# A change to a kernel

A Trainium2 kernel in raw Bass. Each change is traced through the code before it is run; then its result is given, and at the end why.

## The inputs

From the reference program:

~~~python
kernel_name = 'mk_vit_tower_d1_tok_img768_r4_e5d518'
~~~

The reference program's inputs, by name, type and shape:

~~~text
x: float32 [16, 2, 128, 128]
L0_tok_proj_w: float32 [192, 512]
L0_tok_proj_b: float32 [192]
L0_tok_pos_emb: float32 [1, 64, 192]
L0_attn_in_proj_w: float32 [768, 192]
L0_attn_conv_w: float32 [384, 1, 4]
L0_attn_conv_b: float32 [384]
L0_attn_x_proj_w: float32 [80, 384]
L0_attn_dt_proj_w: float32 [384, 48]
L0_attn_dt_proj_b: float32 [384]
L0_attn_A_log: float32 [384, 16]
L0_attn_D: float32 [384]
L0_attn_out_proj_w: float32 [192, 384]
L0_attn_alpha: float32 [384]
L0_attn_feature_gating: float32 [384]
L0_ffn_gate_w: float32 [8, 192]
L0_ffn_w1: float32 [8, 512, 192]
L0_ffn_w2: float32 [8, 192, 512]
L0_ffn_w3: float32 [8, 512, 192]
L0_ffn_ws1: float32 [512, 192]
L0_ffn_ws2: float32 [192, 512]
L0_ffn_ws3: float32 [512, 192]
~~~

## The kernel

This version passes the check below. Parts that the changes do not touch are left out, as marked.

~~~python
import numpy as np
import concourse.bass as bass
import concourse.mybir as mybir
from concourse.alu_op_type import AluOpType as ALU
from contextlib import ExitStack
F32 = mybir.dt.float32
F32R = mybir.dt.float32r
I32 = mybir.dt.int32
U32 = mybir.dt.uint32
ACT = mybir.ActivationFunctionType
AX = mybir.AxisListType
B, C_IN, IMG, PATCH = 16, 2, 128, 16
S = (IMG // PATCH) ** 2
D = 192
DA, DB = 128, D - 128
PD = C_IN * PATCH * PATCH
PK = PD // 128
T = B * S
TT = T // 128
G = 2
GT = T // G
GB = B // G
TPG = TT // G
I = 384
IC = I // 128
N = 16
R = 48
K = 4
NQ = 4
NB = N // NQ
PAIRS = TPG // 2
SLICES = NB * PAIRS
UNIT = 2 * NQ * 128
# ... lines 34 to 39 stand in the diff
SLOT_TILES = (2 * T + E * 127) // 128
TILES = TT + SLOT_TILES
ROW = 2 * DA + 4
FIRST_EXPERT, WEIGHT, TOKEN = 2 * DA, 2 * DA + 1, 2 * DA + 3
EPS = 1e-5
PARAMS = K + 1 + 1 + N + 1 + 1 + 1
P_CW, P_CB, P_DTB, P_A, P_D, P_ALPHA, P_FG = 0, K, K + 1, K + 2, K + 2 + N, K + 3 + N, K + 4 + N
def program(nc, xT_d, projT_d, projb_d, pos_d, inT_d, par_d, xpT_d, dtT_d, outT_d, gateT_d, w13T_d, w2T_d, out_d):
    ctx = ExitStack()
    with ctx:
# ... lines 50 to 55 left out
        STAGE = 3
        front_at = -(-nc.sbuf_base // 32) * 32
        sb("front_memory", [128, 3584])
        at = [front_at]
        def place(name, shape, dt=F32):
            size = -(-4 * int(np.prod(shape[1:])) // 32) * 32
            t = nc.alloc_sbuf_tensor_at(name, shape, dt, offset=at[0])
            at[0] += size
            return t
# ... lines 65 to 67 left out
        xpT = place("xpT", [128, IC, XP])
# ... lines 69 to 72 left out
        at[0] = front_at
        raw = place("raw", [128, STAGE, 2 * HID])
        W13 = 3 * 2 * HID
        LATE = 37376
# ... lines 77 to 93 stand in the diff
        xs_low = place("xs_low", [128, 2, 2, 128], F32R)
        ysb = place("ysb", [128, 2, D])
# ... lines 96 to 103 left out
        par = sb("par", [128, IC, PARAMS])
        negA = sb("negA", [128, IC, N])
        diagD = sb("diagD", [128, IC, 128])
        outT = sb("outT", [128, IC, D])
        gateTa = sb("gateTa", [DA, E])
        gateTb = sb("gateTb", [DB, E])
        ident = sb("ident", [128, 128])
        ones = sb("ones", [128, 128])
        before = sb("before", [128, 128])
# ... lines 113 to 116 left out
        h0 = sb("h0", [128, TT, D])
        xn = sb("xn", [128, TT, ROW])
        stats = sb("stats", [128, TT, 6])
        mv = sb("mv", [128, TT, 2])
        veps = sb("veps", [128, TT])
        rstd = sb("rstd", [128, TT])
        xnT = sb("xnT", [128, 2, T])
        ssm_at = -(-nc.sbuf_base // 32) * 32
        ssm = sb("ssm", [XP, G, GT])
        at[0] = ssm_at
        lg = place("lg", [128, TT, E])
# ... lines 128 to 146 left out
        sg = sb("sg", [128, G, IC, GT])
# ... lines 148 to 150 left out
        at[0] = sg_at
# ... lines 152 to 154 left out
        assert at[0] <= sg_at + 4 * G * IC * GT
# ... lines 156 to 162 stand in the diff
        ld_pos = sem("ld_pos")
# ... lines 164 to 169 left out
        low_ok = sem("low_ok")
        ident_ok = sem("ident_ok")
# ... lines 172 to 177 left out
        aggr_ok = sem("aggr_ok")
# ... lines 179 to 181 left out
        xn_tr = sem("xn_tr")
        xnT_ok = sem("xnT_ok")
        in_mm = sem("in_mm")
        pads_ok = sem("pads_ok")
        hidden_ok = sem("hidden_ok")
        conv_ok = sem("conv_ok")
        h_ok = sem("h_ok")
# ... lines 189 to 193 left out
        bt_ok = sem("bt_ok")
        diag_pool = sem("diag_pool")
        diag_act = sem("diag_act")
        uT_mm = sem("uT_mm")
        uT_ok = sem("uT_ok")
        dt_mm = sem("dt_mm")
        dt_lin = sem("dt_lin")
        lnp_ok = sem("lnp_ok")
        expA_ok = sem("expA_ok")
        negA_ok = sem("negA_ok")
        diag_ok = sem("diag_ok")
        dt_ok = sem("dt_ok")
        u_ok = sem("u_ok")
        starts_ok = sem("starts_ok")
        decay_ok = sem("decay_ok")
        dbu_mm = sem("dbu_mm")
        scan_ok = sem("scan_ok")
        cs_ok = sem("cs_ok")
        nsum_mm = sem("nsum_mm")
        yT_ok = sem("yT_ok")
        ysum_mm = sem("ysum_mm")
        yevac = sem("yevac")
        y_ok = sem("y_ok")
        op_mm = sem("op_mm")
        h1_ok = sem("h1_ok")
        zero_ok = sem("zero_ok")
        zero_st = sem("zero_st")
# ... lines 221 to 244 left out
        token_ok = sem("token_ok")
# ... lines 246 to 252 stand in the diff
        def of_unit(n):
            return n // (IC * SLICES), n // SLICES % IC, n % SLICES
        def unit_banks(n):
            return ps[:, 2 * (n % 2):2 * (n % 2) + 2, :]
# ... lines 257 to 269 stand in the diff
            act.wait_ge(raw_ld[v % STAGE], raw_count(v))
            act.activation(w13[:, e, 2 * half, :], raw[:, v % STAGE, :], ACT.Copy).then_inc(high_ok, 1)
        def raw_count(v):
            return 16 * sum(1 + HALVES[x][1] for x in range(v % STAGE, v + 1, STAGE))
        def low_part(eng, v):
            e, half = HALVES[v]
            eng.wait_ge(high_ok, v + 1)
            wait(eng, low_ok, v)
            rows = slice(DB * half, 128)
            eng.tensor_tensor(w13[rows, e, 1 + half, :], raw[rows, v % STAGE, :],
                              w13[rows, e, 2 * half, :].bitcast(F32), ALU.subtract).then_inc(low_ok, 1)
# ... lines 281 to 301 left out
        def _(sp):
# ... lines 303 to 306 left out
            def load_half(v):
                e, half = HALVES[v]
                wait(sp, low_ok, v - STAGE + 1)
                if half == 0:
                    sp.dma_start(raw[:, v % STAGE, :], w13T_d[e, 0:DA, :]).then_inc(raw_ld[v % STAGE], 16)
                else:
                    for rows in (slice(0, DB), slice(DB, 128)):
                        sp.dma_start(raw[rows, v % STAGE, :], w13T_d[e, DA:D, :]).then_inc(raw_ld[v % STAGE], 16)
# ... lines 315 to 332 left out
            sp.wait_ge(c_st[1], 16 * NB)
            for z in range(NB):
                load_c(1, z)
            sp.wait_ge(dt_mm, IC * G)
# ... lines 337 to 347 stand in the diff
                sp.dma_start(xs[:, r, :], rows_v[n][:, 0:2 * DA]).then_inc(xs_ld[r], 16)
# ... lines 349 to 366 stand in the diff
            load_rows(4, 0)
            with sp.Fori(0, (SLOT_TILES - 5) // 2) as j:
                for n in range(5, 7):
                    load_rows(j * 2 + n, n % 2)
            sp.wait_ge(sum_st, 16 * SLOT_TILES)
        def inverse_deviation(pool, chain, n):
            pool.wait_ge(aggr_ok, n + 1)
            sl = slice(TPG * (n % G), TPG * (n % G) + TPG)
            chain(pool.tensor_scalar(veps[:, sl], mv[:, sl, 1], EPS, 1.0, ALU.add, ALU.mult))
            pool.tensor_tensor(rstd[:, sl], veps[:, sl], neghalf[:, :], ALU.pow).then_inc(rstd_ok, 1)
# ... lines 377 to 384 left out
        def _(pool):
            link = [0]
            def chain(ins):
                link[0] += 1
                ins.then_inc(pool_c, 1)
                pool.wait_ge(pool_c, link[0])
# ... lines 391 to 400 left out
            pool.tensor_copy(xn[:, :, TOKEN], token_i[:, 0:TT]).then_inc(ids_ok, 1)
            chain(pool.memset(zeros[:, :, :], 0.0))
            pool.tensor_copy(zeros[:, :, TOKEN], token_i[:, TT:TT + 1].to_broadcast([128, 4])).then_inc(zero_ok, 1)
            pool.wait_ge(ident_ok, 2)
# ... lines 405 to 411 stand in the diff
                        diagB[:, s, q, :, :], ident[:, :].unsqueeze(1).to_broadcast([128, NQ, 128]),
                        bT[:, 0, 2 * a + q, NQ * z:NQ * (z + 1)].unsqueeze(2).to_broadcast([128, NQ, 128]), ALU.mult)
# ... lines 414 to 429 stand in the diff
            for t in range(TT):
                for k in range(2):
                    pool.indirect_dma_start(
                        out=rows_d, out_offset=bass.IndirectOffsetOnAxis(ap=pos_i[:, k, t:t + 1], axis=0),
                        in_=xn[:, t, :], in_offset=None).then_inc(scat_st, 16)
# ... lines 435 to 449 left out
                    add_result(bass.ds(j * 2 + n, 1), j * 2 + (n + TT), n % 2)
# ... lines 451 to 459 stand in the diff
        def _(act):
            link = [0]
            def chain(ins):
                link[0] += 1
                ins.then_inc(act_c, 1)
                act.wait_ge(act_c, link[0])
# ... lines 466 to 476 left out
            act.dma_start(gateTb[:, :], gateT_d[DA:D, :]).then_inc(ld_mid, 16)
            act.wait_ge(zero_ok, 1)
            for z in range(0, SLOT_TILES, 4):
                end = min(z + 4, SLOT_TILES)
                act.dma_start(rows_v[z:end].rearrange("s p d -> p s d"), zeros[:, 0:end - z, :]).then_inc(zero_st, 16)
# ... lines 482 to 488 stand in the diff
                if m < IC:
                    act.activation(hp[:, g, m, :, K - 1:],
                                   ps[:, PROJ_BANK[n], :].rearrange("p (b s) -> p b s", b=GB),
                                   ACT.Copy).then_inc(hidden_ok, 1)
                else:
                    act.activation(sg[:, g, m - IC, :], ps[:, PROJ_BANK[n], :],
                                   ACT.Copy if g else ACT.Silu).then_inc(hidden_ok, 1)
            def dt_linear(g, i):
                act.wait_ge(dt_mm, IC * g + i + 1)
                x = ps[:, FBANK if g else 1 + i, :]
                act.activation(dt[:, g, i, :], x, ACT.Identity, bias=par[:, i, P_DTB:P_DTB + 1])
# ... lines 500 to 511 stand in the diff
                z, a = s // PAIRS, s % PAIRS
                for q in range(2):
                    for n in range(NQ):
                        c = NQ * z + n
                        last = act.activation(diagB[:, s, q, n, :], ident[:, :], ACT.Copy,
                                              scale=bT[:, g, 2 * a + q, c:c + 1])
                last.then_inc(diag_act, 1)
            def decays_of(k):
                g, i, z = k // (IC * NB), k // NB % IC, k % NB
                act.wait_ge(dt_ok, IC * g + i + 1)
                if k >= DBUF:
                    act.wait_ge(scan_ok, PAIRS * (k - DBUF + 1))
                for n in range(NQ):
                    c = NQ * z + n
                    last = act.activation(
                        decays[:, k % DBUF, :, :, n, :].rearrange("p a q (b s) -> p (a q) b s", b=2)[:, :, :, 1:],
                        dt[:, g, i, :].rearrange("p (a b s) -> p a b s", a=TPG, b=2)[:, :, :, 1:], ACT.Exp,
                        scale=negA[:, i, c:c + 1])
                last.then_inc(decay_ok, 1)
            def y_transposed(z):
                act.wait_ge(nsum_mm, SLICES * (z + 1))
                if z >= 2:
                    act.wait_ge(ysum_mm, z - 1)
                act.activation(yT(z), summed_banks(z), ACT.Copy).then_inc(yT_ok, 1)
# ... lines 536 to 542 left out
            for i in range(IC):
                conv_silu(i)
                projected(IC + i)
# ... lines 546 to 570 stand in the diff
                    dt_linear(1, k - 6)
                if k == 8:
                    dt_softplus(1)
                if k == 11:
                    act.wait_ge(bt_ok, 2)
                if 11 <= k < 15:
# ... lines 577 to 599 stand in the diff
                    source = xnT[:, :, 128 * s:128 * (s + 1)]
# ... lines 601 to 603 left out
                act.activation(xs_high[:, r, :, :], source, ACT.Copy).then_inc(x_high_ok, 1)
            def silu(s, r):
                act.wait_ge(up_a, s + 1)
                wait(act, hm_ok, s - 1)
                act.activation(sa[:, r, :], ps[:, r, :], ACT.Silu).then_inc(sa_ok, 1)
            def h_copy(s, r):
                act.wait_ge(hm_tr, s + 1)
# ... lines 611 to 623 stand in the diff
        @block.vector
        def _(dve):
            link = [0]
            def chain(ins):
# ... lines 628 to 647 stand in the diff
                    dve.tensor_scalar(xn[:, t, 0:D], h0[:, t, :], mv[:, t, 0:1], rstd[:, t:t + 1],
                                      ALU.subtract, ALU.mult).then_inc(xn_ok, 1)
                if n >= G:
                    dve.wait_ge(xn_ok, TPG * (n + 1))
                    tiles = slice(TPG * (n % G), TPG * (n % G) + TPG)
                    dve.tensor_copy(xn[:, tiles, D:2 * DA], xn[:, tiles, DA:D]).then_inc(ends_ok, 1)
# ... lines 654 to 659 stand in the diff
            summed_rows(0, embedded, h0_ok)
            summed_rows(1, embedded, h0_ok, (0, 0))
# ... lines 662 to 669 left out
            def scan_coefficients(g):
                dve.wait_ge(xp_mm, g + 1)
                dve.tensor_copy(ssm[:, g, :], ps[0:XP, FBANK if g else 0, :]).then_inc(ssm_ok, 1)
            def b_columns(g):
                dve.wait_ge(bt_mm, g + 1)
                dve.tensor_copy(bT[:, g, :, :], ps[:, FBANK if g else 0, 0:TPG * N].rearrange("p (a n) -> p a n", a=TPG)
# ... lines 676 to 682 stand in the diff
                    ins = dve.scalar_tensor_tensor(out, hp[:, g, i, :, k:k + S], par[:, i, P_CW + k:P_CW + k + 1],
                                                   out, ALU.mult, ALU.add)
                    if k == K - 1:
# ... lines 686 to 716 stand in the diff
                if n >= SLOTS:
                    dve.wait_ge(nsum_mm, n - SLOTS + 1)
                dve.tensor_tensor_scan(
                    states[:, n % SLOTS, :], decays[:, n // PAIRS % DBUF, n % PAIRS, :, :, :].rearrange("p q n s -> p (q n s)"),
                    unit_banks(n).rearrange("p b n -> p (b n)"), 0.0, ALU.mult, ALU.add).then_inc(scan_ok, 1)
            def gated_sum(z):
                g, i = z // IC, z % IC
                dve.wait_ge(ysum_mm, z + 1)
                dve.wait_ge(hidden_ok, 4 * IC + 1 if g else 3 * IC)
                dve.tensor_tensor(sg[:, g, i, :], ps[:, YBANK, :], sg[:, g, i, :], ALU.mult).then_inc(yevac, 1)
# ... lines 727 to 757 stand in the diff
                dve.wait_ge(lexp_ok, 1)
                chain(dve.tensor_reduce(red[:, 1, :], sc[:, :, :], AX.X, ALU.add))
# ... lines 760 to 767 left out
            def one_hots():
# ... lines 769 to 780 left out
            def token_weights():
# ... lines 782 to 789 left out
            def tile_counts():
# ... lines 791 to 815 left out
            def slot_weights():
# ... lines 817 to 841 left out
            def result(s, r):
# ... lines 843 to 849 left out
                n = slice(s - TT, s - TT + 1) if isinstance(s, int) else bass.ds(s + -TT, 1)
# ... lines 851 to 859 stand in the diff
        @block.tensor
# ... lines 861 to 876 stand in the diff
            for t in range(TT):
                if t <= TPG:
# ... lines 879 to 889 left out
            def project(n):
                g, m = ORDER[n]
                if n in PROJ_FREE:
                    pe.wait_ge(hidden_ok, PROJ_FREE[n])
                pe.matmul(ps[:, PROJ_BANK[n], :], inTa[:, 128 * m:128 * (m + 1)], xnT[:, 0, GT * g:GT * (g + 1)],
                          start=True, stop=False)
                pe.matmul(ps[:, PROJ_BANK[n], :], inTb[:, 128 * m:128 * (m + 1)], xnT[0:DB, 1, GT * g:GT * (g + 1)],
# ... lines 897 to 906 stand in the diff
                pe.wait_ge(ssm_ok, g + 1)
                rows = slice(ROW_B, ROW_B + N)
                for q in range(TPG):
                    last = pe.transpose(ps[:, FBANK if g else 0, N * q:N * (q + 1)], ssm[rows, g, 128 * q:128 * (q + 1)],
                                        ident[rows, rows])
# ... lines 912 to 918 stand in the diff
                    pe.wait_ge(ssm_ok, 1)
                pe.matmul(ps[:, FBANK if g else 1 + i, :], dtT[:, 128 * i:128 * (i + 1)], ssm[0:R, g, :],
                          start=True, stop=True).then_inc(dt_mm, 1)
            def u_transposes(g, i):
# ... lines 923 to 932 stand in the diff
            pe.wait_ge(ld_par, 48)
# ... lines 934 to 941 left out
            coefficients(0)
# ... lines 943 to 952 stand in the diff
                    pe.wait_ge(bt_ok, 1)
# ... lines 954 to 956 left out
                if s == 0:
# ... lines 958 to 968 stand in the diff
                                     diagB[:, s, q, :, :].rearrange("p n t -> p (n t)"), start=True, stop=True)
                last.then_inc(dbu_mm, 1)
            def summed(n):
                z, s = n // SLICES, n % SLICES
                pe.wait_ge(cs_ok, n + 1)
                if s == 0:
# ... lines 975 to 981 stand in the diff
# ... lines 982 to 987 left out
            def skip_and_sum(z):
                g, i = z // IC, z % IC
                if z:
# ... lines 991 to 1015 stand in the diff
                    if n == 26:
                        pe.wait_ge(uT_ok, IC * G)
# ... lines 1018 to 1041 stand in the diff
            def x_transposes(s, r):
# ... lines 1043 to 1072 left out
                last.then_inc(hm_tr, 1)
# ... lines 1074 to 1094 stand in the diff
                    pe.matmul(o, ones[:, :], mcum[:, :, :].rearrange("p e t -> p (e t)"), start=True, stop=True)
# ... lines 1096 to 1140 left out
~~~

## The check

Each version is built for the chip and then run in the instruction-level simulator with its race detector on. The run must end, and the outputs must be finite and agree with the reference within bounds. A version can fail by a data race, a semaphore race, a deadlock, NaN or inf, wrong values, a read of memory that it has not written, or a refusal by the build. The simulator fills memory that was never written with NaN and refuses most reads of bytes that still belong to an earlier tile. The race detector takes semaphore waits and drains, with what follows from them, as order. Queue order serves between TensorE's matmuls and transposes, except in the row-tile case below; on another engine it does not order a compute instruction's write after an earlier compute instruction's read, whatever the distance. It also counts as data races, when nothing orders them, two engines on one PSUM bank and 32-partition quadrant, reads included; two matmuls from different row tiles of one tiling mode into one bank and quadrant; and two Pool instructions in which different Q7 cores both read or both write the same 16 partitions, the cores being counted from each operand's start partition. A wait on an engine's compute instruction covers its earlier compute instructions. Most reads of SBUF or PSUM bytes last written under another tensor's name are refused, padding included.

## Change 1, to the kernel above

~~~diff
--- before.py
+++ after.py
@@ -34,6 +34,7 @@
 UNITS = G * IC * SLICES
 ROW_B, ROW_C, XP = 64, 96, 112
 SLOTS, DBUF = 4, 3
+POOL_SLICES = 5
 E = 8
 HID = 512
 HC = HID // 128
@@ -77,17 +78,20 @@
         late_at = -(-nc.sbuf_base // 32) * 32
         sb("late_memory", [128, LATE])
         at[0] = late_at
-        dt = place("dt", [128, G, IC, GT])
-        uT = place("uT", [128, G, IC, GT])
+        steps_and_inputs = place("dt_uT", [128, G, 2, IC, GT])
+        dt, uT = (steps_and_inputs[:, :, n, :, :] for n in range(2))
         diagB = place("diagB", [128, SLICES, 2, NQ, 128])
         decays = place("decays", [128, DBUF, 2, 2, NQ, 128])
-        h = place("h", [128, G, IC, GT])
         states = place("states", [128, SLOTS, UNIT])
+        u = place("u", [128, IC, GT])
+        hid1 = place("hidden1", [128, IC, GT])
+        w13_end = at[0]
+        hid = [place("hidden0", [128, IC, GT]), hid1]
         c_all = place("c_all", [128, SLICES, UNIT])
-        u = place("u", [128, IC, GT])
         assert at[0] <= late_at + 4 * LATE
         at[0] = late_at
         w13 = place("w13", [128, E + 1, 3, 2 * HID], F32R)
+        assert at[0] == w13_end
         w2 = place("w2", [128, E + 1, HC * D])
         xs = place("xs", [128, 2, 2 * DA])
         xs_high = place("xs_high", [128, 2, 2, 128], F32R)
@@ -156,7 +160,7 @@
         xT = c_all[:, :, :].rearrange("p s n -> p (s n)")[:, 0:PK * T].rearrange("p (k t) -> p k t", k=PK)
         hp = states[:, :, :].rearrange("p r n -> p (r n)")[:, 0:G * IC * GB * (S + K - 1)].rearrange(
             "p (g i b s) -> p g i b s", g=G, i=IC, b=GB)
-        zeros = uT[:, :, :, :].rearrange("p g i n -> p (g i n)")[:, 0:4 * ROW].rearrange("p (s d) -> p s d", s=4)
+        zeros = uT[:, 1, :, :].rearrange("p i n -> p (i n)")[:, 0:4 * ROW].rearrange("p (s d) -> p s d", s=4)
         ps = ctx.enter_context(nc.psum_tensor("ps", [128, 8, 512], F32))
         ld_x = [sem(f"ld_x{n}") for n in range(TPG + 1)]
         ld_proj = sem("ld_proj")
@@ -246,7 +250,8 @@
         add_start = sem("add_start")
         spare_st = sem("spare_st")
         sum_st = sem("sum_st")
-        OBANK = (0, 7)
+        def with_output_bank(t):
+            return ps[:, FBANK, 256 * (t % 2):256 * (t % 2) + D]
         ORDER = [(0, 0), (0, 1), (0, 2), (1, 0), (1, 1), (1, 2), (0, 3), (0, 4), (0, 5), (1, 3), (1, 4), (1, 5)]
         PROJ_BANK = [4, 5, 6, 7, 4, 5, 5, 6, 7, 7, 7, 7]
         YBANK, FBANK = 6, 7
@@ -257,13 +262,13 @@
         def summed_banks(z):
             return ps[:, 4 + z % 2, :]
         def yT(z):
-            return xnT[:, z % 2, 0:GT]
+            return xnT[:, z % 2, GT * (z // IC):GT * (z // IC + 1)]
         rows_v = rows_d.rearrange("(s p) d -> s p d", p=128)
         sum_v = out_d.rearrange("(s p) d -> s p d", p=128)
         HALVES = [(e, half) for e in range(E + 1) for half in range(2)]
-        IN_DT, BEFORE_DOWN, BEFORE_SCATTER = 2, 6, 8
+        IN_DT, BEFORE_SCATTER = 2, 10
         def late_halves(s):
-            first = BEFORE_SCATTER + 2 * (s - 2)
+            first = BEFORE_SCATTER + 2 * (s - 3)
             return range(max(first, BEFORE_SCATTER), min(first + 2, len(HALVES)))
         def high_part(act, v):
             e, half = HALVES[v]
@@ -337,11 +342,18 @@
             sp.wait_ge(in_mm, 4 * IC)
             for v in range(STAGE):
                 load_half(v)
-            sp.wait_ge(cs_ok, UNITS)
-            for e in range(E + 1):
+            def load_w2(e):
                 sp.dma_start(w2[:, e, :].rearrange("p (c d) -> p c d", c=HC),
                              w2T_d[e].rearrange("(c p) d -> p c d", p=128)).then_inc(ld_w2 if e else ld_w2s, 16)
-            for v in range(STAGE, BEFORE_SCATTER + STAGE):
+            sp.wait_ge(ysum_mm, IC)
+            for e in range(2):
+                load_w2(e)
+            for v in range(STAGE, IN_DT + STAGE):
+                load_half(v)
+            sp.wait_ge(cs_ok, UNITS)
+            for e in range(2, E + 1):
+                load_w2(e)
+            for v in range(IN_DT + STAGE, IN_DT + STAGE + 3):
                 load_half(v)
             def load_rows(n, r):
                 wait(sp, xs_tr, n - 1)
@@ -349,18 +361,16 @@
             def store_shared(n):
                 sp.wait_ge(ysb_ok, n + 1)
                 sp.dma_start(sum_v[n], ysb[:, n % 2, :]).then_inc(y_st[n % 2], 16)
-            EARLY = TT // 2 + 1
+            EARLY = TT - 1
             for n in range(EARLY):
-                for v in late_halves(n + 1):
-                    if v + STAGE < len(HALVES):
-                        load_half(v + STAGE)
+                first = IN_DT + STAGE + 3 + 2 * n
+                for v in range(first, min(first + 2, len(HALVES))):
+                    load_half(v)
                 store_shared(n)
             sp.wait_ge(scat_st, 16 * 2 * TT)
             for n in range(2):
                 load_rows(n, n)
             sp.dma_start(info[:, :, :], rows_v[:, :, 2 * DA:].rearrange("s p d -> p s d")).then_inc(info_ld, 16)
-            for n in range(EARLY, TT - 1):
-                store_shared(n)
             for n in range(2, 4):
                 load_rows(n, n % 2)
             store_shared(TT - 1)
@@ -405,7 +415,7 @@
             for g in range(G):
                 inverse_deviation(pool, chain, g)
             pool.wait_ge(bt_ok, 1)
-            for s in range(SLICES // 2):
+            for s in range(POOL_SLICES):
                 z, a = s // PAIRS, s % PAIRS
                 for q in range(2):
                     ins = pool.tensor_tensor(
@@ -414,16 +424,22 @@
                 ins.then_inc(diag_pool, 1)
             for n in range(UNITS):
                 weighted(pool, n)
-                if n == 17:
-                    for i in range(IC):
-                        pool.wait_ge(dt_ok, IC + i + 1)
-                        pool.tensor_tensor(u[:, i, :], dt[:, 1, i, :], h[:, 1, i, :], ALU.mult).then_inc(u_ok, 1)
-            for v in range(BEFORE_DOWN):
+                if n in (17, 18, 19):
+                    i = n - 17
+                    pool.wait_ge(dt_ok, IC + i + 1)
+                    pool.tensor_tensor(u[:, i, :], dt[:, 1, i, :], hid[1][:, i, :], ALU.mult).then_inc(u_ok, 1)
+                if n in (36, 38):
+                    pool.wait_ge(cs_ok, n + 1)
+                    low_part(pool, (n - 36) // 2)
+                    pool.wait_ge(low_ok, (n - 34) // 2)
+                if n == 41:
+                    inverse_deviation(pool, chain, G)
+            pool.wait_ge(cs_ok, UNITS)
+            for v in range(IN_DT, IN_DT + 2):
                 low_part(pool, v)
-            pool.wait_ge(low_ok, BEFORE_DOWN)
-            for g in range(G):
-                inverse_deviation(pool, chain, G + g)
-            for v in range(BEFORE_DOWN, BEFORE_SCATTER):
+            pool.wait_ge(low_ok, IN_DT + 2)
+            inverse_deviation(pool, chain, G + 1)
+            for v in range(IN_DT + 2, BEFORE_SCATTER):
                 low_part(pool, v)
             pool.wait_ge(low_ok, BEFORE_SCATTER)
             pool.wait_ge(pos_ok, 1)
@@ -451,9 +467,9 @@
         def transposed_to_sbuf(act, n):
             g = n % G
             act.wait_ge(xn_tr, n + 1)
-            bank, end = (2, DB) if n < G else (4, 128)
-            act.activation(xnT[:, 0, g * GT:(g + 1) * GT], ps[:, bank, :], ACT.Copy).then_inc(xnT_ok, 1)
-            act.activation(xnT[0:end, 1, g * GT:(g + 1) * GT], ps[0:end, bank + 1, :], ACT.Copy).then_inc(xnT_ok, 1)
+            banks, end = ((2, 3), DB) if n < G else ((FBANK, 4), 128)
+            act.activation(xnT[:, 0, g * GT:(g + 1) * GT], ps[:, banks[0], :], ACT.Copy).then_inc(xnT_ok, 1)
+            act.activation(xnT[0:end, 1, g * GT:(g + 1) * GT], ps[0:end, banks[1], :], ACT.Copy).then_inc(xnT_ok, 1)
             if n >= G:
                 act.wait_ge(xnT_ok, 2 * (n + 1))
         @block.scalar
@@ -482,7 +498,7 @@
             act.dma_start(sum_v[TT], zeros[:, 0, 0:D]).then_inc(spare_st, 16)
             def conv_silu(i):
                 act.wait_ge(conv_ok, i + 1)
-                act.activation(h[:, 0, i, :], h[:, 0, i, :], ACT.Silu).then_inc(h_ok, 1)
+                act.activation(hid[0][:, i, :], hid[0][:, i, :], ACT.Silu).then_inc(h_ok, 1)
             def projected(n):
                 g, m = ORDER[n]
                 act.wait_ge(in_mm, n + 1)
@@ -500,12 +516,13 @@
                 act.activation(u[:, i, :], x, ACT.Abs, bias=par[:, i, P_DTB:P_DTB + 1]).then_inc(dt_lin, 1)
             def dt_softplus(g):
                 act.wait_ge(dt_lin, IC * (g + 1))
+                act.preload_act_table_set("natural_log_exp_and_others")
                 chain(act.activation(u[:, :, :], u[:, :, :], ACT.Exp, scale=-1.0))
                 for i in range(IC):
                     act.activation(u[:, i, :], u[:, i, :], ACT.Ln, bias=1.0).then_inc(lnp_ok, 1)
             def u_transposed(g, i):
                 act.wait_ge(uT_mm, IC * g + i + 1)
-                act.activation(uT[:, g, i, :], ps[:, FBANK if g else 4, :], ACT.Copy).then_inc(uT_ok, 1)
+                act.activation(uT[:, g, i, :], ps[:, FBANK if g or i else 4, :], ACT.Copy).then_inc(uT_ok, 1)
             def diagonals(g, s):
                 if g:
                     act.wait_ge(dbu_mm, 2 * SLICES + s + 1)
@@ -546,25 +563,26 @@
             for i in range(IC):
                 dt_linear(0, i)
             dt_softplus(0)
-            act.wait_ge(zero_st, 16 * -(-SLOT_TILES // 4))
-            act.wait_ge(spare_st, 16)
+            act.wait_ge(bt_ok, 1)
+            diagonals(0, 5)
             act.wait_ge(negA_ok, 1)
             act.wait_ge(starts_ok, 1)
             u_transposed(0, 0)
             decays_of(0)
-            act.wait_ge(bt_ok, 1)
-            for k in range(1, G * IC * NB):
+            decays_of(1)
+            diagonals(0, 6)
+            decays_of(2)
+            diagonals(0, 7)
+            decays_of(3)
+            act.wait_ge(conv_ok, IC * G)
+            act.activation(hid[1][:, :, :], hid[1][:, :, :], ACT.Silu).then_inc(h_ok, IC)
+            for n in range(2 * IC, 3 * IC):
+                projected(n)
+            u_transposed(0, 1)
+            for k in range(4, G * IC * NB):
                 decays_of(k)
-                if k == 1:
-                    u_transposed(0, 1)
+                if k == 5:
                     u_transposed(0, 2)
-                if k == 2:
-                    for s in range(SLICES // 2, SLICES):
-                        diagonals(0, s)
-                    act.wait_ge(conv_ok, IC * G)
-                    act.activation(h[:, 1, :, :], h[:, 1, :, :], ACT.Silu).then_inc(h_ok, IC)
-                    for n in range(2 * IC, 3 * IC):
-                        projected(n)
                 if 6 <= k < 6 + IC:
                     if k == 6:
                         act.wait_ge(uT_mm, IC)
@@ -577,23 +595,23 @@
                     for s in range(PAIRS * (k - 11), PAIRS * (k - 10)):
                         diagonals(1, s)
                 if k == 12:
+                    act.wait_ge(zero_st, 16 * -(-SLOT_TILES // 4))
+                    act.wait_ge(spare_st, 16)
                     for i in range(IC):
                         u_transposed(1, i)
                 if 15 <= k < 15 + IC:
                     projected(3 * IC + k - 15)
+                if k == 17:
+                    act.wait_ge(dbu_mm, IC * SLICES)
+                    for v in range(IN_DT):
+                        high_part(act, v)
                 if k == 18:
                     act.wait_ge(hidden_ok, 4 * IC)
                     act.activation(sg[:, 1, :, :], sg[:, 1, :, :], ACT.Silu).then_inc(hidden_ok, 1)
                 if k % NB == NB - 1 and k >= 2 * NB - 1:
                     y_transposed(k // NB - 1)
-            act.wait_ge(decay_ok, G * IC * NB)
-            for v in range(IN_DT):
-                high_part(act, v)
-            act.wait_ge(dbu_mm, UNITS)
-            y_transposed(G * IC - 1)
-            for v in range(IN_DT, BEFORE_DOWN):
-                high_part(act, v)
             transposed_to_sbuf(act, G)
+            act.wait_ge(cs_ok, UNITS - 1)
             def x_high(s, r):
                 wait(act, up_c, s - 1)
                 if isinstance(s, int) and s < TT:
@@ -611,13 +629,21 @@
                 act.activation(hT[:, r, :, :], ps[:, 5, :].rearrange("p (c n) -> p c n", c=HC),
                                ACT.Copy).then_inc(hT_ok, 1)
             def between(s):
-                if s == -1:
-                    for v in range(BEFORE_DOWN, BEFORE_SCATTER):
+                if s == 0:
+                    act.wait_ge(dbu_mm, UNITS)
+                    y_transposed(G * IC - 1)
+                    act.wait_ge(ysum_mm, G * IC)
+                    for v in range(IN_DT, IN_DT + 2):
                         high_part(act, v)
+                if s == 1:
                     transposed_to_sbuf(act, G + 1)
-                if s == 0:
+                    for v in range(IN_DT + 2, IN_DT + 5):
+                        high_part(act, v)
+                if s == 2:
                     act.wait_ge(lmax_ok, 1)
                     act.activation(sc[:, :, :], lg[:, :, :], ACT.Exp).then_inc(lexp_ok, 1)
+                    for v in range(IN_DT + 5, BEFORE_SCATTER):
+                        high_part(act, v)
                 for v in late_halves(s):
                     high_part(act, v)
             stage_loop(act, [(1, silu), (2, x_high), (0, h_copy)], between)
@@ -628,20 +654,25 @@
                 link[0] += 1
                 ins.then_inc(dve_c, 1)
                 dve.wait_ge(dve_c, link[0])
+            def statistics(t, added):
+                dve.wait_ge(added, t + 1)
+                dve.bn_stats(stats[:, t, :], h0[:, t, :])
+            def moments(g, added):
+                tiles = range(TPG * g, TPG * (g + 1))
+                dve.wait_ge(added, TPG * (g + 1))
+                chain(dve.bn_stats(stats[:, tiles[-1], :], h0[:, tiles[-1], :]))
+                for t in tiles:
+                    last = dve.bn_aggr(mv[:, t, :], stats[:, t, :])
+                last.then_inc(aggr_ok, 1)
             def summed_rows(g, add, added, last_norm=None):
                 tiles = range(TPG * g, TPG * (g + 1))
                 for t in tiles:
                     add(t)
                     if t > tiles[0]:
-                        dve.wait_ge(added, t)
-                        dve.bn_stats(stats[:, t - 1, :], h0[:, t - 1, :])
+                        statistics(t - 1, added)
                     if last_norm and t == tiles[last_norm[1]]:
                         normed(last_norm[0])
-                dve.wait_ge(added, TPG * (g + 1))
-                chain(dve.bn_stats(stats[:, t, :], h0[:, t, :]))
-                for t in tiles:
-                    last = dve.bn_aggr(mv[:, t, :], stats[:, t, :])
-                last.then_inc(aggr_ok, 1)
+                moments(g, added)
             def normed(n):
                 dve.wait_ge(rstd_ok, n + 1)
                 for t in range(TPG * (n % G), TPG * (n % G) + TPG):
@@ -654,6 +685,7 @@
             dve.memset(hp[:, :, :, :, 0:K - 1].rearrange("p g i b s -> p (g i b) s"), 0.0).then_inc(pads_ok, 1)
             dve.wait_ge(ld_pos, 48)
             chain(dve.tensor_tensor(posb[:, :], posb[:, :], projb[:, :], ALU.add))
+            dve.memset(decays[:, :, :, :, :, 0::S].rearrange("p r a q n b -> p (r a q n) b"), 0.0).then_inc(starts_ok, 1)
             def embedded(t):
                 dve.wait_ge(patch_mm, t + 1)
                 dve.tensor_tensor(h0[:, t, :], ps[:, t % 2, 0:D], posb[:, :], ALU.add).then_inc(h0_ok, 1)
@@ -676,7 +708,7 @@
                                 ).then_inc(bt_ok, 1)
             def convolved(g, i):
                 dve.wait_ge(hidden_ok, IC * g + i + 1)
-                out = h[:, g, i, :].rearrange("p (b s) -> p b s", b=GB)
+                out = hid[g][:, i, :].rearrange("p (b s) -> p b s", b=GB)
                 chain(dve.tensor_scalar(out, hp[:, g, i, :, 0:S], par[:, i, P_CW:P_CW + 1],
                                         par[:, i, P_CB:P_CB + 1], ALU.mult, ALU.add))
                 for k in range(1, K):
@@ -686,31 +718,27 @@
                         ins.then_inc(conv_ok, 1)
                     else:
                         chain(ins)
+            dve.wait_ge(ident_ok, 2)
+            for i in range(IC):
+                dve.tensor_scalar(diagD[:, i, :], ident[:, :], par[:, i, P_D:P_D + 1], None,
+                                  ALU.mult).then_inc(diag_ok, 1)
+            dve.wait_ge(expA_ok, 1)
+            dve.tensor_scalar(negA[:, :, :], negA[:, :, :], -1.0, None, ALU.mult).then_inc(negA_ok, 1)
             for i in range(IC):
                 convolved(0, i)
             convolved(1, 0)
             scan_coefficients(0)
             b_columns(0)
-            for i in range(1, IC):
-                convolved(1, i)
-            dve.wait_ge(ident_ok, 2)
-            dve.wait_ge(conv_ok, IC * G)
-            dve.memset(decays[:, :, :, :, :, 0::S].rearrange("p r a q n b -> p (r a q n) b"), 0.0).then_inc(starts_ok, 1)
-            for i in range(IC):
-                dve.tensor_scalar(diagD[:, i, :], ident[:, :], par[:, i, P_D:P_D + 1], None,
-                                  ALU.mult).then_inc(diag_ok, 1)
-            dve.wait_ge(expA_ok, 1)
-            dve.tensor_scalar(negA[:, :, :], negA[:, :, :], -1.0, None, ALU.mult).then_inc(negA_ok, 1)
-            def time_steps(g):
-                for i in range(IC):
-                    dve.wait_ge(lnp_ok, IC * g + i + 1)
-                    chain(dve.scalar_tensor_tensor(dt[:, g, i, :], dt[:, g, i, :], 0.0, u[:, i, :],
-                                                   ALU.max, ALU.add))
-                    end = dt[:, g, i, S - 1::S]
-                    dve.tensor_scalar(end, end, par[:, i, P_ALPHA:P_ALPHA + 1], None, ALU.mult).then_inc(dt_ok, 1)
-                    if g == 0:
-                        dve.wait_ge(dt_ok, i + 1)
-                        dve.tensor_tensor(u[:, i, :], dt[:, 0, i, :], h[:, 0, i, :], ALU.mult).then_inc(u_ok, 1)
+            convolved(1, 1)
+            def time_step(g, i):
+                dve.wait_ge(lnp_ok, IC * g + i + 1)
+                chain(dve.scalar_tensor_tensor(dt[:, g, i, :], dt[:, g, i, :], 0.0, u[:, i, :],
+                                               ALU.max, ALU.add))
+                end = dt[:, g, i, S - 1::S]
+                dve.tensor_scalar(end, end, par[:, i, P_ALPHA:P_ALPHA + 1], None, ALU.mult).then_inc(dt_ok, 1)
+                if g == 0:
+                    dve.wait_ge(dt_ok, i + 1)
+                    dve.tensor_tensor(u[:, i, :], dt[:, 0, i, :], hid[0][:, i, :], ALU.mult).then_inc(u_ok, 1)
             def scanned(n):
                 dve.wait_ge(decay_ok, n // PAIRS + 1)
                 dve.wait_ge(dbu_mm, n + 1)
@@ -727,31 +755,41 @@
                 dve.wait_ge(yevac, z + 1)
                 end = sg[:, g, i, S - 1::S]
                 dve.tensor_scalar(end, end, par[:, i, P_FG:P_FG + 1], None, ALU.mult).then_inc(y_ok, 1)
-            time_steps(0)
+            def with_output(t):
+                dve.wait_ge(op_mm, t + 1)
+                dve.tensor_tensor(h0[:, t, :], with_output_bank(t), h0[:, t, :], ALU.add).then_inc(h1_ok, 1)
+            time_step(0, 0)
             for n in range(UNITS):
                 scanned(n)
-                if n == 6:
+                if n == 1:
+                    convolved(1, 2)
+                    dve.wait_ge(conv_ok, IC * G)
+                if n in (3, 5):
+                    time_step(0, (n - 1) // 2)
+                if n == 7:
                     scan_coefficients(1)
                 if n == 8:
                     b_columns(1)
-                if n == 16:
-                    time_steps(1)
+                if n in (16, 17, 18):
+                    time_step(1, n - 16)
                 if n % SLICES == SLICES - 2 and n >= SLICES:
                     gated_sum(n // SLICES - 1)
-            gated_sum(G * IC - 1)
-            dve.wait_ge(xn_tr, G)
-            def with_output(t):
-                dve.wait_ge(op_mm, t + 1)
-                dve.tensor_tensor(h0[:, t, :], ps[:, OBANK[t % 2], 0:D], h0[:, t, :], ALU.add).then_inc(h1_ok, 1)
-            summed_rows(0, with_output, h1_ok)
-            summed_rows(1, with_output, h1_ok, (G, 1))
+                if 36 <= n < 36 + TPG:
+                    with_output(n - 36)
+                    if n > 36:
+                        statistics(n - 37, h1_ok)
+                if n == 36 + TPG:
+                    moments(0, h1_ok)
+                if n == 44:
+                    normed(G)
             def over_e(ap):
                 return ap.unsqueeze(2).to_broadcast([128, TT, E])
             def second_rows():
-                normed(G + 1)
+                gated_sum(G * IC - 1)
+                summed_rows(1, with_output, h1_ok)
             def shifted_logits():
                 dve.wait_ge(lg_mm, G)
-                chain(dve.tensor_copy(lg[:, :, :], ps[:, 7, 0:TT * E].rearrange("p (t e) -> p t e", t=TT)))
+                chain(dve.tensor_copy(lg[:, :, :], ps[:, 4, 0:TT * E].rearrange("p (t e) -> p t e", t=TT)))
                 chain(dve.tensor_reduce(red[:, 0, :], lg[:, :, :], AX.X, ALU.max))
                 dve.tensor_tensor(lg[:, :, :], lg[:, :, :], over_e(red[:, 0, :]), ALU.subtract).then_inc(lmax_ok, 1)
             def top_two():
@@ -851,9 +889,11 @@
                 dve.tensor_tensor(ysb[:, r, :], ps[:, 6 + r, 0:D], weight[:, n].to_broadcast([128, D]),
                                   ALU.mult).then_inc(ysb_ok, 1)
             def between(s):
-                for stage in {-1: (second_rows,), 0: (shifted_logits, top_two), 1: (one_hots, token_weights),
-                              2: (tile_counts, slots), 3: (tile_experts,), TT + 1: (slot_weights,)}.get(s, ()):
+                for stage in {0: (second_rows,), 2: (shifted_logits, top_two), 3: (one_hots, token_weights),
+                              4: (tile_counts, slots), 5: (tile_experts,), TT + 1: (slot_weights,)}.get(s, ()):
                     stage()
+                if s == 1:
+                    normed(G + 1)
                 for v in late_halves(s):
                     low_part(dve, v)
             stage_loop(dve, [(1, gated), (2, x_low), (-1, result)], between)
@@ -861,16 +901,19 @@
         def _(pe):
             def transposes(n):
                 g = n % G
-                if n:
-                    pe.wait_ge(xnT_ok, 2 * n)
-                bank, end = (2, DB) if n < G else (4, 128)
+                if n < G:
+                    banks, end = (2, 3), DB
+                else:
+                    banks, end = (FBANK, 4), 128
+                if n == 1:
+                    pe.wait_ge(xnT_ok, 2)
                 for q in range(TPG):
                     pe.wait_ge(xn_ok, TPG * n + q + 1)
-                    pe.transpose(ps[:, bank, 128 * q:128 * (q + 1)], xn[:, TPG * g + q, 0:DA], ident[:, :])
+                    pe.transpose(ps[:, banks[0], 128 * q:128 * (q + 1)], xn[:, TPG * g + q, 0:DA], ident[:, :])
                 if n >= G:
                     pe.wait_ge(ends_ok, n - G + 1)
                 for q in range(TPG):
-                    last = pe.transpose(ps[0:end, bank + 1, 128 * q:128 * (q + 1)], xn[:, TPG * g + q, DA:DA + end],
+                    last = pe.transpose(ps[0:end, banks[1], 128 * q:128 * (q + 1)], xn[:, TPG * g + q, DA:DA + end],
                                         ident[:, :])
                 last.then_inc(xn_tr, 1)
             pe.wait_ge(ld_proj, 16)
@@ -897,10 +940,10 @@
                           start=False, stop=True).then_inc(in_mm, 1)
             def coefficients(g):
                 if g:
-                    pe.wait_ge(hidden_ok, 3 * IC)
+                    pe.wait_ge(uT_ok, 2)
                 for i in range(IC):
                     pe.wait_ge(h_ok, IC * g + i + 1)
-                    last = pe.matmul(ps[0:XP, FBANK if g else 0, :], xpT[:, i, :], h[:, g, i, :],
+                    last = pe.matmul(ps[0:XP, FBANK if g else 0, :], xpT[:, i, :], hid[g][:, i, :],
                                      start=(i == 0), stop=(i == IC - 1))
                 last.then_inc(xp_mm, 1)
             def b_transposes(g):
@@ -912,7 +955,7 @@
                 last.then_inc(bt_mm, 1)
             def time_step_product(g, i):
                 if g:
-                    pe.wait_ge(bt_ok, 2)
+                    pe.wait_ge(uT_ok, IC)
                     if i:
                         pe.wait_ge(dt_lin, IC * g + i)
                 else:
@@ -923,10 +966,14 @@
                 pe.wait_ge(u_ok, IC * g + i + 1)
                 if g:
                     pe.wait_ge(dt_lin, IC * G)
+                elif i == 1:
+                    pe.wait_ge(hidden_ok, 3 * IC)
+                elif i == 2:
+                    pe.wait_ge(bt_ok, 2)
                 if i:
                     pe.wait_ge(uT_ok, IC * g + i)
                 for q in range(TPG):
-                    last = pe.transpose(ps[:, FBANK if g else 4, 128 * q:128 * (q + 1)], u[:, i, 128 * q:128 * (q + 1)],
+                    last = pe.transpose(ps[:, FBANK if g or i else 4, 128 * q:128 * (q + 1)], u[:, i, 128 * q:128 * (q + 1)],
                                         ident[:, :])
                 last.then_inc(uT_mm, 1)
             pe.wait_ge(xnT_ok, 2)
@@ -943,10 +990,11 @@
             for i in range(IC):
                 time_step_product(0, i)
             b_transposes(0)
-            for n in range(2 * IC, 3 * IC):
+            for n in range(2 * IC, 3 * IC - 1):
                 project(n)
             pe.wait_ge(diag_ok, IC)
             u_transposes(0, 0)
+            project(3 * IC - 1)
             def inputs(n):
                 g, i, s = of_unit(n)
                 if n == 0:
@@ -958,11 +1006,11 @@
                     pe.wait_ge(uT_ok, IC * g + i + 1)
                 if i == 0:
                     if g:
-                        pe.wait_ge(diag_act, SLICES // 2 + s + 1)
-                    elif s < SLICES // 2:
+                        pe.wait_ge(diag_act, SLICES - POOL_SLICES + s + 1)
+                    elif s < POOL_SLICES:
                         pe.wait_ge(diag_pool, s + 1)
                     else:
-                        pe.wait_ge(diag_act, s - SLICES // 2 + 1)
+                        pe.wait_ge(diag_act, s - POOL_SLICES + 1)
                 for q in range(2):
                     t = 2 * (s % PAIRS) + q
                     last = pe.matmul(unit_banks(n)[:, q, :], uT[:, g, i, 128 * t:128 * (t + 1)],
@@ -975,7 +1023,7 @@
                     if z >= 2:
                         pe.wait_ge(yT_ok, z - 1)
                     else:
-                        pe.wait_ge(uT_ok, IC) if z == 0 else pe.wait_ge(hidden_ok, 2 * IC + 1)
+                        pe.wait_ge(uT_ok, 1) if z == 0 else pe.wait_ge(hidden_ok, 2 * IC + 1)
                 for q in range(2):
                     t = 2 * (s % PAIRS) + q
                     for c in range(NQ):
@@ -991,25 +1039,38 @@
                     pe.wait_ge(yevac, z)
                 else:
                     pe.wait_ge(hidden_ok, 2 * IC + 2)
-                pe.matmul(ps[:, YBANK, :], diagD[:, i, :], h[:, g, i, :], start=True, stop=True)
+                pe.matmul(ps[:, YBANK, :], diagD[:, i, :], hid[g][:, i, :], start=True, stop=True)
                 pe.wait_ge(yT_ok, z + 1)
                 for q in range(TPG):
                     last = pe.matmul(ps[:, YBANK, 128 * q:128 * (q + 1)], yT(z)[:, 128 * q:128 * (q + 1)], ident[:, :],
                                      start=False, stop=True, is_transpose=True, skip_group_check=True)
                 last.then_inc(ysum_mm, 1)
+            def output(t):
+                g, q = t // TPG, t % TPG
+                if q == 0:
+                    pe.wait_ge(y_ok, IC * (g + 1))
+                    pe.wait_ge(xnT_ok, 2 * (G + 1)) if g else pe.wait_ge(hidden_ok, 4 * IC)
+                if t >= 2:
+                    pe.wait_ge(h1_ok, t - 1)
+                for i in range(IC):
+                    last = pe.matmul(with_output_bank(t), sg[:, g, i, 128 * q:128 * (q + 1)], outT[:, i, :],
+                                     start=(i == 0), stop=(i == IC - 1))
+                last.then_inc(op_mm, 1)
             LAG = SLOTS - 1
             for n in range(UNITS):
                 inputs(n)
-                if n in (1, 2):
-                    u_transposes(0, n)
+                if 34 <= n < 34 + TPG:
+                    output(n - 34)
                 if n >= LAG:
                     summed(n - LAG)
-                if n == 6:
+                if n in (6, 10):
+                    u_transposes(0, (n - 2) // 4)
+                if n == 7:
                     coefficients(1)
-                if n == 8:
+                if n == 9:
                     b_transposes(1)
-                if n in (9, 11, 13):
-                    time_step_product(1, (n - 9) // 2)
+                if n in (10, 12, 14):
+                    time_step_product(1, (n - 10) // 2)
                 if n in (20, 21, 22):
                     u_transposes(1, n - 20)
                 if n in (26, 28, 30):
@@ -1018,24 +1079,13 @@
                     project(3 * IC + (n - 26) // 2)
                 if n >= SLICES + LAG and n % SLICES == LAG + 1:
                     skip_and_sum(n // SLICES - 1)
-            for n in range(UNITS - LAG, UNITS):
+            transposes(G)
+            for n in range(UNITS - LAG, UNITS - 1):
                 summed(n)
-            skip_and_sum(G * IC - 1)
-            for t in range(TT):
-                g, q = t // TPG, t % TPG
-                if q == 0:
-                    pe.wait_ge(y_ok, IC * (g + 1))
-                if t >= 2:
-                    pe.wait_ge(h1_ok, t - 1)
-                for i in range(IC):
-                    last = pe.matmul(ps[:, OBANK[t % 2], 0:D], sg[:, g, i, 128 * q:128 * (q + 1)], outT[:, i, :],
-                                     start=(i == 0), stop=(i == IC - 1))
-                last.then_inc(op_mm, 1)
-            pe.wait_ge(h1_ok, TT)
             def logits(g):
                 pe.wait_ge(xnT_ok, 2 * (G + g + 1))
                 for t in range(TPG * g, TPG * (g + 1)):
-                    o = ps[:, 7, t * E:(t + 1) * E]
+                    o = ps[:, 4, t * E:(t + 1) * E]
                     pe.matmul(o, xnT[:, 0, 128 * t:128 * (t + 1)], gateTa[:, :], start=True, stop=False)
                     last = pe.matmul(o, xnT[0:DB, 1, 128 * t:128 * (t + 1)], gateTb[:, :], start=False, stop=True)
                 last.then_inc(lg_mm, 1)
@@ -1074,21 +1124,30 @@
             def down(s, r):
                 we = expert(w2, s)
                 pe.wait_ge(hT_ok, s + 1)
+                if isinstance(s, int) and s == 0:
+                    pe.wait_ge(yevac, G * IC)
+                if isinstance(s, int) and s == 1:
+                    pe.wait_ge(xnT_ok, 2 * (G + 2))
                 wait(pe, ysb_ok, s - 1)
                 for c in range(HC):
                     last = pe.matmul(ps[:, 6 + r, 0:D], hT[:, r, c, :], we[:, c * D:(c + 1) * D],
                                      start=(c == 0), stop=(c == HC - 1))
                 last.then_inc(down_mm, 1)
             def between(s):
-                if s == -2:
-                    transposes(G)
-                    logits(0)
-                    transposes(G + 1)
+                if s == -1:
                     pe.wait_ge(ld_w2s, 16)
                     pe.wait_ge(low_ok, 2)
                 if s == 0:
+                    summed(UNITS - 1)
+                    skip_and_sum(G * IC - 1)
+                    for t in range(TPG, TT):
+                        output(t)
+                if s == 1:
+                    transposes(G + 1)
+                if s == 2:
+                    logits(0)
                     logits(1)
-                if s == 2:
+                if s == 4:
                     pe.wait_ge(mcum_ok, 1)
                     pe.wait_ge(consts_ok, 3)
                     o = ps[:, 4, 0:E * (TT + 1)]
~~~

### Trace

1. The diff, in order.
 - `POOL_SLICES = 5` is new.
 - The late memory is re-laid: `dt_uT`, `hidden1`, `w13_end`, `hidden0`, then `c_all`.
 - `zeros` moves to `uT[:, 1]`.
 - `OBANK = (0, 7)` becomes `with_output_bank(t)`, which is bank 7 at column 0 or 256.
 - `yT` gets a per-group column half of `xnT`. `BEFORE_SCATTER` becomes 10 and `late_halves` shifts.
 - SP loads `w2` and `raw` halves earlier.
 - Pool builds five diagonal slices and interleaves u products, low parts 0 and 1, and `inverse_deviation(G)`.
 - ACT uses banks (7, 4) for late transposes, preloads a table set, reorders diagonals and decays, runs high parts at k == 17, and moves y_transposed(5) into `between(0)`.
 - DVE splits `statistics` and `moments`, spreads convolutions and time steps, runs with_output(0..3) at n = 36..39, normed(G) at 44, and the second group in `between(0)`.
 - PE runs output(0..3) at n = 34..37, output(4..7) in `between(0)`, and puts logits in bank 4.

2. Layout. With GT = 512, SLICES = 8 and UNIT = 1024, the floats are 6144 + 8192 + 6144 + 4096 + 1536 + 1536 = 27648. `w13` takes 9·3·1024 = 27648, so `assert at[0] == w13_end` holds. Adding hid0 (1536) and c_all (8192) gives 37376 = LATE. The space is exact.

3. Does the early `w2` load hit live data? w2 begins at 27648 with 768 floats per e, so e = 0, 1 fill exactly hid0 (27648..29183). The last reader of hid0 is skip_and_sum(2), and `sp.wait_ge(ysum_mm, IC)` follows it. DVE's u product read hid0 before `u_ok`, on which PE waited earlier. The other experts land in c_all after `cs_ok, UNITS`.

4. High parts 0 and 1 at k == 17 write w13 floats 0..3071, which are dt and uT of g = 0. The uT reads end by `act.wait_ge(dbu_mm, IC * SLICES)` = 24. ACT's own reads of dt g0 end with decays_of(11), and ACT queue order does not order the later write. decays_of(17) waited for `scan_ok` 30, and scanned(29) needed `decay_ok` 15, so decays up to k = 14 are complete. That chain covers it.

5. ACT waits only for `cs_ok, UNITS - 1` = 47 before the stage loop. xs_high sits at 35072..35583, which is c_all offset 5888..6399, in slices 5 and 6. Unit 47 reads slice 7 (7168 up). These are disjoint, so 47 is enough for xs_high. Placements after `ysb` are left out.

6. `yT` against `xnT`: y_transposed(3) overwrites `xnT[:, 1, 512:1024]`, input of project(9..11), which PE issues at n = 26, 28, 30. It waits for `nsum_mm` 32, raised by summed(31) at PE n = 34, so those reads precede it. y_transposed(5) writes the same half after `ysum_mm` 4, which closes z = 3. transposed_to_sbuf(G) writes columns 0:512 only.

7. Output, first group. Both parities now sit in bank 7: t = 0 at columns 0..191, t = 1 at 256..447. Can PE write one half while DVE reads the other?
 - output(0) and output(1) are issued at PE n = 34 and 35. with_output(0) follows scanned(36), which waits `dbu_mm` 37 from inputs(36), issued after output(1). This is ordered.
 - output(2) at n = 36 waits `h1_ok` 1, so with_output(0) is done. with_output(1) follows scanned(37), hence inputs(37), which is after output(2).
 - output(3) waits `h1_ok` 2. with_output(2) follows scanned(38), hence inputs(38), after output(3). with_output(3) at 39 has no bank-7 writer beside it; transposes(G) waits for `xn_ok`.
 The unit interleave, not the two semaphores alone, keeps this group apart.

8. Is that interleave a deadlock? output(2) needs with_output(0), which needs scanned(36), which needs `nsum_mm` 33 from summed(32) at PE n = 35, already issued. output(3) needs scanned(37), hence `nsum_mm` 34 from summed(33) at n = 36, also issued. Pool's wait for `aggr_ok` 3 at n = 41 is met by DVE at n = 40, and normed(G) at 44 follows `rstd_ok` 3. No cycle appears.

9. Output, second group. PE `between(0)` runs `for t in range(TPG, TT): output(t)` back to back, with no inputs(n) between. DVE runs `summed_rows(1, with_output, h1_ok)`.
 - output(4) waits `y_ok` 6 and `xnT_ok` 6, writes bank 7 columns 0..191, and raises `op_mm` to 5.
 - with_output(4) waits `op_mm` 5, then reads bank 7 columns 0..191 on all 128 partitions.
 - output(5) waits `pe.wait_ge(h1_ok, t - 1)` = 4. Group 0 has already brought h1_ok to 4, so this passes at once and it writes bank 7 columns 256..447.
 Nothing puts with_output(4) before or after output(5): one needs only op_mm 5, the other only h1_ok 4.

10. Do disjoint columns save it? The Trainium skill's PSUM page says a TensorE write and a VectorE read on one bank and 32-partition quadrant collide even at disjoint columns; only another bank or quadrant is safe. Both accesses cover all four quadrants of bank 7. The check counts this as a data race.

11. Does it recur? output(6) waits h1_ok 5, while with_output(5) waits op_mm 6, raised by output(5). So output(6) and with_output(5) are also unordered, and likewise output(7) and with_output(6). Formerly t and t+1 used banks 0 and 7, where the distance-two wait sufficed.

12. Remaining places. down(0) in bank 6 waits `yevac` 6. down(1) in bank 7 waits `xnT_ok` 8, after all outputs. Logits in bank 4 are read by `shifted_logits` after `lg_mm` 2, and the mcum product there waits `mcum_ok`, later on DVE. No earlier fault is visible. The stage-loop body and the x_transposes code are left out.

13. Weighing: layout, early loads and the first output group hold. The second output group shares bank 7 between PE and DVE with a wait one step too loose, and no schedule orders the pair. The forecast is a PSUM bank conflict between output(5) and with_output(4).

Verdict before the run: it fails with a data race (chance of passing: 4 in 100).

### Result

The version failed with a data race.

~~~text
PsumBankConflict: PSUM bank conflict (core 0): DVE READ(ps) and the earlier PE WRITE(ps) both use PSUM bank 7, partitions 0-31, and nothing orders them: the earlier instruction is PE instruction #664 and engine DVE is only synchronized with PE instructions through #661.
Prior Instruction I-2714 :  PE Matmult out=[dt.float32@ps_set+3840:[[4096, 128], [1, 192]]] in=[dt.float32@outT_set+384:[[576, 128], [1, 192]], dt.float32@sg_set+2688:[[3072, 128], [1, 128]]] start_tensor_calc=False stop_tensor_calc=True tile_size=(128, 128) tile_position=(0, 0)  update:S[op_mm]++1
Current Instruction I-1522 : DVE TensorTensor wait:S[op_mm]>=5 out=[dt.float32@h0_set+768:[[1536, 128], [1, 192]]] in=[dt.float32@ps_set+3584:[[4096, 128], [1, 192]], dt.float32@h0_set+768:[[1536, 128], [1, 192]]] op=AluOpType.add  update:S[h1_ok]++1
~~~

## Trying a fix

Step 9 found this fault: PE #664 is the closing matmul of output(5) at ps+3840, while with_output(4), waiting for `op_mm` 5, is covered only through #661. Step 11 names the later pairs. Second-group outputs must await the preceding read; group 0 cannot without deadlock.

~~~diff
--- before.py
+++ after.py
@@ -1052,5 +1052,5 @@
                     pe.wait_ge(xnT_ok, 2 * (G + 1)) if g else pe.wait_ge(hidden_ok, 4 * IC)
                 if t >= 2:
-                    pe.wait_ge(h1_ok, t - 1)
+                    pe.wait_ge(h1_ok, t if g else t - 1)
                 for i in range(IC):
                     last = pe.matmul(with_output_bank(t), sg[:, g, i, 128 * q:128 * (q + 1)], outT[:, i, :],
~~~

In group 1, output(t) now follows with_output(t - 1), which closes the pairs at t = 5, 6 and 7. There is no cycle: with_output(t - 1) needs only `op_mm` t, raised by the previous output, and the statistics between need earlier sums. Group 0 keeps its count, because output(2) waiting for `h1_ok` 2 would block inputs(37). The remaining risk is a second fault in the stage loop, whose body is left out, around banks 4 and 5. Chance of passing: 77 in 100.

The patched version failed with a data race.

~~~text
PsumBankConflict: PSUM bank conflict (core 0): PE WRITE(ps) and the earlier Activation READ(ps) both use PSUM bank 4, partitions 0-31, and nothing orders them: the earlier instruction is Activation instruction #271 and engine PE is only synchronized with Activation instructions through #269. Two engines may not access one 2048-byte PSUM bank within the same 32-partition quadrant at the same time, reads included and whether or not their bytes overlap (here partitions 0-127 on Activation and 0-127 on PE): the bank is one single-ported RAM per partition and the hardware does not arbitrate. On trn2 the NEFF runs to completion and NRT reports TRAINIUM_NC_ERROR_TYPE_PSUM_COLLISION (NRT_EXEC_COMPLETED_WITH_ERR, code 1004), a colliding read can return corrupted data and a colliding Activation or DVE write is mostly dropped; measured for every pairing of a PE write, an Activation read or write and a DVE read or write in one block, clean across quadrants and across banks. Order the two with a semaphore wait, or put them on different banks. (neuron-cc's scheduler fences such pairs, in a pass co
~~~

### A second try, on top of the first

The bank-7 race is gone; a hidden fault now shows. PE's write and Activation #271's read meet in bank 4, PE being covered through #269; the message is cut before the operands. Likely #271 is the second copy of transposed_to_sbuf(G + 1), and the write is logits(0), which the change moved to banks 4 and `s == 2`. It waits for `xnT_ok` 6, the first group's copies; only logits(1) waits for 8. down(1) waits for 8 too, but likely comes later. Both logits must wait for 8. Second slip: `EARLY = TT - 1` puts store_shared(6) before load_rows(0). With the printed stage offsets, result(6) falls in step 7, after x_low(8) in step 6, which likely needs that load: a cycle. Stores 5 and 6 belong behind the loads.

~~~diff
--- before.py
+++ after.py
@@ -362,5 +362,5 @@
                 sp.wait_ge(ysb_ok, n + 1)
                 sp.dma_start(sum_v[n], ysb[:, n % 2, :]).then_inc(y_st[n % 2], 16)
-            EARLY = TT - 1
+            EARLY = TT // 2 + 1
             for n in range(EARLY):
                 first = IN_DT + STAGE + 3 + 2 * n
@@ -372,4 +372,6 @@
                 load_rows(n, n)
             sp.dma_start(info[:, :, :], rows_v[:, :, 2 * DA:].rearrange("s p d -> p s d")).then_inc(info_ld, 16)
+            for n in range(EARLY, TT - 1):
+                store_shared(n)
             for n in range(2, 4):
                 load_rows(n, n % 2)
@@ -1084,5 +1086,5 @@
                 summed(n)
             def logits(g):
-                pe.wait_ge(xnT_ok, 2 * (G + g + 1))
+                pe.wait_ge(xnT_ok, 2 * (G + G))
                 for t in range(TPG * g, TPG * (g + 1)):
                     o = ps[:, 4, t * E:(t + 1) * E]
~~~

All four late copies now precede any logits write to bank 4. No new cycle arises, since logits(1) waited for 8 at the same place with nothing but matmuls before it. `EARLY` 5 still loads every half: the last pair, 16 and 17, comes at n = 4. Stores 5 and 6 return to the order that passed before, ahead of load_rows(2). The risk is another fault in the left-out stage loop, later than the point reached. Chance of passing: 74 in 100.

The patched version passed the check.

The passing run confirms that ordering the second output group and both logits writes clears the two reported races; a chip was not tried. It does not test the `EARLY` hunk alone: its deadlock, like the order of down(1) and logits(0), is a guess at the left-out stage loop. "must await the preceding read" holds only while both halves share bank 7. The patch cures, giving up the overlap of output(t + 1) with with_output(t) and the early stores 5 and 6.

## Why change 1 failed

The deciding rule is the check's, and the Trainium skill's PSUM page agrees: two engines on one bank and quadrant conflict unless something orders them, disjoint columns included. Before the change, neighbouring outputs lay in banks 0 and 7, so a wait two behind was enough.

The second fault falls under the same rule. Before the change the logits had bank 7, while the late transposes and their copies had banks 4 and 5, so of the late copies logits(0) needed only the first group's. The change put the logits into a bank that the second group's copy still reads, and left that wait as it was.

A run on a chip could go wrong as well: the page gives `PSUM_COLLISION` and wrong data for colliding reads when the accesses overlap.

The trace in hindsight. The forecast was right. Steps 9 and 10 decided it, with the exact pair output(5) and with_output(4). The later pairs in step 11 follow from the same waits, but no run shows them.

Step 12 is wrong where it clears the logits: it checks the reader after them and not the ACT copy before them. `logits(0)` writes bank 4 after `xnT_ok` 6 only, while that copy ends at 8. The first try's run then stopped on bank 4 between PE and ACT, which fits this pair; the message is cut before its operands, so the pair is inferred from the code. The wait for 8 in `down(1)` would help only if it came first, and that depends on the left-out stage loop. The patched version puts the wait in `logits` itself.

Step 4 is false in "write w13 floats 0..3071": `w13[:, e, 2 * half, :]` gives 0..1023 and 2048..3071; the middle 1024 are written by low part 0 (low part 1 rewrites partitions 64 to 127 of 2048..3071). Its ordering argument stands. Steps 7 and 8 recount correctly for the first group.

To carry over. When double-buffered PSUM outputs move from two banks into two column ranges of one bank on the same quadrants, recheck each "two behind" wait: PE's write of t + 1 must be ordered against the other engine's read of t, including in the group where no other instructions are interleaved. When a product moves to another bank, check its wait against the last reader of that bank too.
